# A change to a kernel

A Trainium2 kernel in raw Bass. Each change is traced through the code before it is run; then its result is given, and at the end why.

## The inputs

From the reference program:

~~~python
kernel_name = 'mk_conv_attn_hybrid_d4_conv_nchw512_r4_b388df'
~~~

The reference program's inputs, by name, type and shape:

~~~text
x: float32 [16, 128, 16, 16]
L0_conv_wq_r: float32 [128]
L0_conv_wv_r: float32 [64, 128]
L0_conv_w_up: float32 [128, 64]
L0_conv_wq_l: float32 [64, 128]
L0_conv_wv_l: float32 [64, 128]
L1_conv_W_fc: float32 [384, 128]
L1_conv_b_fc: float32 [384]
L1_conv_W_last: float32 [128, 128]
L1_conv_b_last: float32 [128]
L2_attn_Wq: float32 [128, 128]
L2_attn_Wk: float32 [128, 128]
L2_attn_Wv: float32 [128, 128]
L2_attn_Wo: float32 [128, 128]
L2_ffn_gate_weight: float32 [16, 128]
L2_ffn_w1: float32 [16, 512, 128]
L2_ffn_w2: float32 [16, 128, 512]
L3_attn_Wq: float32 [128, 128]
L3_attn_Wk: float32 [128, 128]
L3_attn_Wv: float32 [128, 128]
L3_attn_Wo: float32 [128, 128]
L3_attn_bo: float32 [128]
L3_ffn_Ws: float32 [128, 8]
L3_ffn_bs: float32 [8]
L3_ffn_W1: float32 [8, 128, 512]
L3_ffn_b1: float32 [8, 512]
L3_ffn_W2: float32 [8, 512, 128]
L3_ffn_b2: float32 [8, 128]
~~~

## The kernel

This version passes the check below. Parts that the changes do not touch are left out, as marked.

~~~python
import concourse.bass as bass
from concourse import mybir
from contextlib import ExitStack, contextmanager
FP32 = mybir.dt.float32
FP32R = mybir.dt.float32r
BF16 = mybir.dt.bfloat16
INT32 = mybir.dt.int32
UINT32 = mybir.dt.uint32
ALU = mybir.AluOpType
ACT = mybir.ActivationFunctionType
AX = mybir.AxisListType
C = 128
IMAGES, N = 16, 256
TOKENS = IMAGES * N
TILES = TOKENS // 128
H, D = 8, 16
# ... lines 17 to 21 left out
E2, K2 = 16, 2
# ... lines 23 to 28 left out
S2, S3 = slot_tiles(E2, K2), slot_tiles(E3, K3)
# ... lines 30 to 33 left out
        def sb(n, shape, dt=FP32):
            return ctx.enter_context(nc.sbuf_tensor(f"{name}_{n}", shape, dt))
# ... lines 36 to 51 left out
def spatial_gate(nc, x, x_in, w, xf, tokens, consts, ps):
    with stage(nc, "gate") as (sb, sem):
# ... lines 54 to 59 left out
        prob = sb("prob", [128, 2, 2, N])
        weighted = sb("weighted", [128, 2, 2, N])
# ... lines 62 to 83 left out
        prob_ready = sem("prob_ready")
# ... lines 85 to 97 left out
        tokens_ready = sem("tokens_ready")
        chained = sem("chained")
        with nc.Block() as block:
            @block.tensor
            def _(pe):
# ... lines 103 to 114 left out
                for m in range(IMAGES // 2):
                    pe.wait_ge(xn_ready, 2 * m + 2)
                    if m >= 2:
                        pe.wait_ge(prob_ready, m - 1)
# ... lines 119 to 136 left out
                def turn_out(m):
                    pe.wait_ge(out_ready, m + 1)
                    if m >= 2:
                        pe.wait_ge(tokens_ready, m - 1)
# ... lines 141 to 158 left out
            def _(act):
                act.wait_ge(var_ready, 1)
                nc.scalar.activation(square, dev, ACT.Sqrt).then_inc(std_ready, 1)
                for m in range(IMAGES // 2):
# ... lines 163 to 165 left out
                    for a in range(2):
                        b = 2 * m + a
                        last = nc.scalar.activation(prob[:, m % 2, a, :], ps[:, 1 + m % 2, a * N:(a + 1) * N], ACT.Exp,
                                                    bias=peak[:, b:b + 1], accum_out=total[:, b:b + 1])
                    last.then_inc(prob_ready, 1)
# ... lines 171 to 182 left out
                for m in range(IMAGES // 2 + 2):
# ... lines 184 to 189 left out
                    if m >= 2:
                        act.wait_ge(out_turned, m - 1)
                        nc.scalar.activation(tokens[:, 4 * m - 8:4 * m - 4, :].rearrange("p a c -> p (a c)"),
                                             ps[:, 5 + m % 2, :], ACT.Copy).then_inc(tokens_ready, 1)
            @block.gpsimd
            def _(pool):
                for m in range(IMAGES // 2):
                    pool.wait_ge(prob_ready, m + 1)
                    if m >= 2:
                        pool.wait_ge(pooled_part, m - 1)
                    nc.gpsimd.tensor_tensor(weighted[:, m % 2], prob[:, m % 2], xn[:, 2 * m:2 * m + 2, :],
# ... lines 201 to 210 left out
            def _(dve):
# ... lines 212 to 247 left out
                for m in range(IMAGES // 2 + 2):
# ... lines 249 to 253 left out
                    if m >= 2:
                        dve.wait_ge(weighted_ready, m - 1)
                        nc.vector.tensor_reduce(out=pooled[:, 2 * m - 4:2 * m - 2], in_=weighted[:, (m - 2) % 2],
                                                axis=AX.X, op=ALU.add).then_inc(pooled_part, 1)
                dve.wait_ge(prob_ready, IMAGES // 2)
# ... lines 259 to 296 left out
def attend(nc, xf, tokens, rows, weights, consts, q_bias, key_scales, v_bias, o_bias, pick, window_mask, gate, logits,
# ... lines 298 to 302 left out
    LAG = 5
    COUNT = 2 * IMAGES
    SLOTS = 4 * COUNT
    SCORE, KEY_SCORE, PROJECT, HEADS, TURN, MISC = 0, 2, 4, 5, 6, 7
    with stage(nc, "attend") as (sb, sem):
        query = sb("query", [128, 3, N])
        key = sb("key", [128, 3, 2, N])
# ... lines 310 to 317 stand in the diff
        normedT = sb("normedT", [128, 2, 128])
        stats = sb("stats", [128, 2, 2, 6])
# ... lines 320 to 328 left out
        odd_ready = sem("odd_ready")
        v_projected = sem("v_projected")
        vaug_ready = sem("vaug_ready")
# ... lines 332 to 336 left out
        maxT_ready = sem("maxT_ready")
        key_scored = sem("key_scored")
        prob_ready = sem("prob_ready")
        causal_kept = sem("causal_kept")
        masked = sem("masked")
        weighted = sem("weighted")
# ... lines 343 to 346 left out
        normed_turned = sem("normed_turned")
        normedT_ready = sem("normedT_ready")
        out_projected = sem("out_projected")
        tokens_ready = sem("tokens_ready")
# ... lines 351 to 358 left out
        logits_taken = sem("logits_taken")
        def runs(n):
            return 0 <= n < COUNT
        def windowed(n):
# ... lines 363 to 371 stand in the diff
            @block.gpsimd
            def _(pool):
                nc.gpsimd.memset(parts[:].bitcast(FP32), 0.0).then_inc(zeros_set, 1)
                nc.gpsimd.memset(vaug[:], 0.0).then_inc(zeros_set, 1)
                pool.wait_ge(zeros_set, 2)
                nc.gpsimd.memset(vaug[:, :, :, :, :, 16:17], 1.0).then_inc(zeros_set, 1)
# ... lines 378 to 381 left out
                                            o_bias[:, None, :].to_broadcast([128, 8, C]), ALU.add)\
                        .then_inc(bias_added, 1)
# ... lines 384 to 390 stand in the diff
                        .then_inc(causal_kept, 1)
                    pool.wait_ge(causal_kept, k + 1)
# ... lines 393 to 395 left out
                def normalise_rows(n):
# ... lines 397 to 402 left out
                    for a in range(2):
                        t = 2 * image(n) + a
# ... lines 405 to 414 stand in the diff
                def project(n):
                    if n >= 1:
                        pe.wait_ge(query_ready, n)
# ... lines 418 to 423 stand in the diff
                        mm = nc.tensor.matmul(ps[:, PROJECT, i * N:(i + 1) * N], weights[windowed(n)]["qk"][:, i, :],
# ... lines 425 to 434 stand in the diff
                    mm.then_inc(v_projected, 1)
                def score_pairs(s):
                    t = s - LAG
                    first, second = [], []
                    if s < SLOTS:
# ... lines 440 to 442 left out
                            pe.wait_ge(even_ready, n + 1)
                        if m == 2:
# ... lines 445 to 455 stand in the diff
                        rows = slice(32 * groups[i], 32 * groups[i] + 32)
                        a, from_, width, at = piece
                        return nc.tensor.matmul(ps[:, SCORE + i, at:at + width], query[rows, n % 3, a * 128:(a + 1) * 128],
                                                key[rows, n % 3, odd, from_:from_ + width], start=not windowed(n),
                                                stop=not windowed(n) or a == 1)
                    def less_maximum(i, block):
                        n, m = t // 4, t % 4
                        groups, odd = tiles(m)
                        rows = slice(32 * groups[i], 32 * groups[i] + 32)
                        b, from_, width, at = block
                        nc.tensor.matmul(ps[:, KEY_SCORE + i, at:at + width], pick[rows, odd, :],
                                         maxT[rows, n % 2, from_:from_ + width], start=True, stop=False)
                    def by_key(i, block):
                        n, m = t // 4, t % 4
                        groups, odd = tiles(m)
                        rows = slice(32 * groups[i], 32 * groups[i] + 32)
                        b, from_, width, at = block
                        return nc.tensor.matmul(ps[:, KEY_SCORE + i, at:at + width],
# ... lines 474 to 491 stand in the diff
                        pe.wait_ge(max_ready, s)
                    for i in range(2):
                        for c in range(0, 128, columns):
                            nc.tensor.matmul(ps[c:c + columns, SCORE + i, 0:384], window_mask[:, 0:128][:, c:c + columns],
# ... lines 496 to 502 stand in the diff
                def weigh(n, g):
                    if g == 0:
                        pe.wait_ge(vaug_ready, n + 1)
                        if n >= 1:
                            pe.wait_ge(heads_ready, n)
                    if windowed(n):
                        pe.wait_ge(masked, 4 * (n - IMAGES) + 2 * g + 2)
                    else:
                        pe.wait_ge(prob_ready, 4 * n + 2 * g + 2)
# ... lines 512 to 519 stand in the diff
                    pe.wait_ge(heads_ready, n + 1)
                    if n >= 1:
                        pe.wait_ge(normedT_ready, n)
                    if n >= 3:
                        pe.wait_ge(rowsT_ready, n - 2)
                    for g in range(2):
                        for a in range(2):
                            mm = nc.tensor.transpose(ps[:, TURN, (2 * g + a) * 128:(2 * g + a + 1) * 128],
                                                     heads[:, g, a, :], ident)
                    mm.then_inc(heads_turned, 1)
                def turn_normed(n):
# ... lines 531 to 533 left out
                    mm.then_inc(normed_turned, 1)
                def project_out(n):
                    pe.wait_ge(normedT_ready, n + 1)
                    pe.wait_ge(odd_ready, min(n + 5, COUNT))
# ... lines 538 to 544 stand in the diff
                    pe.wait_ge(rows_ready, n + 1)
                    pe.wait_ge(normed_ready, min(2 * n + 6, 2 * COUNT))
                    for a in range(2):
                        mm = nc.tensor.transpose(ps[:, TURN, N + a * 128:N + (a + 1) * 128],
                                                 rows[:, 2 * image(n) + a, 0:C], ident)
                    mm.then_inc(rows_turned, 1)
# ... lines 551 to 591 stand in the diff
            def _(act):
                def take_query(n):
                    act.wait_ge(qk_projected, n + 1)
                    if n >= 3:
                        act.wait_ge(key_scored, 8 * n - 16)
                    if not windowed(n):
                        took = nc.scalar.activation(query[:, n % 3, :], ps[:, PROJECT, 0:N], ACT.Identity,
                                                    bias=q_bias[:, 0:1])
                    else:
                        took = nc.scalar.activation(query[:, n % 3, :], ps[:, PROJECT, 0:N], ACT.Copy)
                    took.then_inc(query_ready, 1)
                def take_even(n):
                    key_scale = key_scales[:, windowed(n)]
                    nc.scalar.activation(key[:, n % 3, 0, :], ps[:, PROJECT, N:2 * N], ACT.Identity,
                                         scale=key_scale[:, 0:1], bias=key_scale[:, 2:3]).then_inc(even_ready, 1)
                def take_max(n):
                    act.wait_ge(max_turned, n + 1)
                    if n >= 2:
                        act.wait_ge(key_scored, 8 * (n - 1))
# ... lines 611 to 620 stand in the diff
                    if n >= 1:
                        act.wait_ge(heads_turned, n)
                    nc.scalar.activation(heads[:].rearrange("p g a n -> p (g a n)"), ps[:, HEADS, :],
                                         ACT.Copy).then_inc(heads_ready, 1)
                def take_normed(n):
                    act.wait_ge(normed_turned, n + 1)
                    if n >= 1:
                        act.wait_ge(out_projected, n)
                    nc.scalar.activation(normedT[:].rearrange("p a n -> p (a n)"), ps[:, TURN, 0:N],
# ... lines 630 to 635 stand in the diff
                        if n >= IMAGES + 2:
                            act.wait_ge(logits_done, n - IMAGES - 1)
                        out = rowsT[:, n % 2, :]
# ... lines 639 to 661 stand in the diff
                    dve.wait_ge(even_ready, n + 1)
                    key_scale = key_scales[:, windowed(n)]
                    nc.vector.tensor_scalar(key[:, n % 3, 1, :], ps[:, PROJECT, N:2 * N], key_scale[:, 1:2],
# ... lines 665 to 677 stand in the diff
                            last = nc.vector.tensor_tensor(
                                out, got, v_bias[:].rearrange("p (r g d) -> p g r d", g=2, d=D), ALU.add)
                    last.then_inc(vaug_ready, 1)
                def maximum(s):
                    (r, _), odd = tiles(s % 4)
                    dve.wait_ge(scored, 2 * s + 2)
                    width = 192 if windowed(s // 4) else 256
                    last = nc.vector.tensor_reduce(out=negmax[:, s // 4 % 2, :, r:r + 2, odd].rearrange("p a r -> p r a"),
                                                   in_=ps[:, SCORE:SCORE + 2, 0:2 * width].rearrange(
# ... lines 687 to 701 left out
                def normalise(n):
                    dve.wait_ge(heads_turned, n + 1)
                    turned = ps[:, TURN, :].rearrange("p (g a r d) -> p g a r d", g=2, a=2, r=4)
                    nc.vector.reciprocal(recip[:], turned[:, :, :, :, 16].rearrange("p g a r -> p (g a r)"))\
                        .then_inc(recip_ready, 1)
                    dve.wait_ge(recip_ready, n + 1)
                    if n >= 1:
                        dve.wait_ge(normed_turned, n)
                    for a in range(2):
                        nc.vector.tensor_tensor(
                            normed[:, a].rearrange("p (r g d) -> p g r d", g=2, d=D), turned[:, :, a, :, 0:16],
                            recip[:].rearrange("p (g a r) -> p g a r", g=2, a=2)[:, :, a, :, None]
                            .to_broadcast([128, 2, 4, 16]), ALU.mult).then_inc(normed_ready, 1)
                def add_out(n):
                    dve.wait_ge(out_projected, n + 1)
# ... lines 717 to 723 stand in the diff
                    for a in range(2):
                        last = nc.vector.bn_stats(stats[:, n % 2, a, :], tokens[:, 2 * image(n) + a, :])
                    last.then_inc(stats_ready, 1)
                    dve.wait_ge(stats_ready, n + 1)
                    if n >= 2:
                        dve.wait_ge(rows_ready, n - 1)
                    for a in range(2):
                        last = nc.vector.bn_aggr(spread[:, n % 2, a, :], stats[:, n % 2, a, :])
                    last.then_inc(spread_ready, 1)
                def take_logits(n):
# ... lines 734 to 762 stand in the diff
              "linear": None}[mode]
    blocks = {"softmax": [(0, 0, 256, 0), (1, 0, 256, 256)], "window": [(0, 0, 192, 0), (1, 128, 128, 192)],
              "linear": [(0, 0, 256, 0), (1, 128, 128, 256)]}[mode]
    WIDE = sum(m for _, _, m, _ in blocks)
    ROOM = 384 if mode == "window" else WIDE
    LAG = 6
    with stage(nc, mode) as (sb, sem):
# ... lines 770 to 774 left out
        vaug = sb("vaug", [128, 2, 2, H, 32])
        prob = sb("prob", [128, H, ROOM])
# ... lines 777 to 779 left out
        normedT = sb("normedT", [128, 2, 128])
# ... lines 781 to 793 left out
        vaug_ready = sem("vaug_ready")
# ... lines 795 to 801 left out
        maxT_ready = sem("maxT_ready")
        key_scored = sem("key_scored")
        prob_ready = sem("prob_ready")
        causal_kept = sem("causal_kept")
        masked = sem("masked")
        weighted = sem("weighted")
# ... lines 808 to 811 left out
        normed_turned = sem("normed_turned")
        normedT_ready = sem("normedT_ready")
        out_projected = sem("out_projected")
        tokens_ready = sem("tokens_ready")
        SCORE, KEY_SCORE, HEADS, MISC = 2, 4, 6, 7
        VALUES, OUTPUT = (MISC, MISC) if softmax else (2, 3)
# ... lines 818 to 831 left out
        AT = {
            "softmax": {
                "project": 1, "high": 1, "low": 2, "spread": (4, 5, 5, 7), "queries": (4, 6), "keys": (5, 7),
                "project_v": 0, "values": 0, "weigh": (3, 7), "take_heads": 6, "turn_heads": 2, "normalise": 2,
                "turn_normed": 4, "take_normed": 5, "project_out": 7, "add_out": 7,
            },
            "window": {
                "project": 1, "high": 1, "low": 2, "spread": (4, 5, 6, 7), "queries": (4, 6), "keys": (5, 7),
                "project_v": 0, "values": 1, "weigh": (3, 7), "take_heads": 7, "turn_heads": 2, "normalise": 3,
                "turn_normed": 5, "take_normed": 5, "project_out": 7, "add_out": 7,
            },
            "linear": {
                "project": 1, "high": 0, "low": 2, "spread": (4, 5, 6, 7), "queries": (4, 6), "keys": (5, 7),
                "project_v": 0, "values": 0, "weigh": (3, 6), "take_heads": 7, "turn_heads": 1, "normalise": 1,
                "turn_normed": 5, "take_normed": 5, "project_out": 7, "add_out": 7,
            },
        }[mode]
        def runs(n):
            return not isinstance(n, int) or 0 <= n < IMAGES
        def after(n, images):
            return not isinstance(n, int) or n >= images
        def lagging(n, u, k):
            return (n, u, k - LAG) if k >= LAG else (n - 1, 1 - u, k + H - LAG)
        with nc.Block() as block:
            @block.gpsimd
            def _(pool):
                if softmax:
                    nc.gpsimd.memset(parts[:].bitcast(FP32), 0.0).then_inc(zeros_set, 1)
                nc.gpsimd.memset(vaug[:], 0.0).then_inc(zeros_set, 1)
                pool.wait_ge(zeros_set, 2 if softmax else 1)
                nc.gpsimd.memset(vaug[:, :, :, :, 16:17], 1.0).then_inc(zeros_set, 1)
# ... lines 863 to 867 left out
                def keep_window(n, u, k):
                    pool.wait_ge(prob_ready, 8 * n + k + 1)
                    both = prob[:, k - 1:k + 1, :].rearrange("p h (b n) -> p h b n", b=2)
                    causal, window = both[:, :, :, 0:128], both[:, :, :, 64:192]
# ... lines 872 to 882 left out
                if mode == "window":
                    nc.gpsimd.memset(prob[:, :, WIDE:], 0.0).then_inc(zeros_set, 1)
# ... lines 885 to 899 left out
            def _(pe):
# ... lines 901 to 924 left out
                def project_v(n, u):
                    pe.wait_ge(xs_ready[u], 8 * n + 16 - 8 * u)
                    if softmax and after(n, 2):
                        pe.wait_ge(tokens_ready, n - 1)
                    if after(n, 1):
                        pe.wait_ge(vaug_ready, n)
                    for a in range(2):
                        mm = nc.tensor.matmul(ps[:, VALUES, a * 128:(a + 1) * 128], xs[:, u, a * 128:(a + 1) * 128],
                                              w["v"][:], start=True, stop=True)
                    mm.then_inc(v_projected, 1)
# ... lines 935 to 938 left out
                def score(n, u, k):
                    stacks(n, k)
                    if k == 3 and after(n, 1):
                        pe.wait_ge(maxT_ready, 2 * n)
                    if k == 7:
                        pe.wait_ge(maxT_ready, 2 * n + 1)
# ... lines 945 to 953 left out
                    for a, first, m, at in pieces:
# ... lines 955 to 967 left out
                def key_score(n, u, k):
                    stacks(n, k)
                    if softmax and k % 4 == 0:
                        pe.wait_ge(maxT_ready, 2 * n + k // 4 + 1)
                    if after(n, 1) or k >= 2:
                        pe.wait_ge(prob_ready, 8 * n + k - 1)
                    rows = slice(64 * (k % 2), 64 * (k % 2) + 64)
                    q, key = stack[rows, u, k // 2, :], stack[rows, u, 4 + k // 2, :]
                    bank = ps[:, KEY_SCORE + k % 2, :]
                    for b, first, m, at in blocks:
# ... lines 978 to 984 left out
                def weigh(n, u, g):
                    if g == 0:
                        pe.wait_ge(vaug_ready, n + 1)
# ... lines 988 to 991 left out
                    else:
                        pe.wait_ge(prob_ready, 8 * n + 4 * g + 4)
# ... lines 994 to 998 left out
                    for b, first, m, at, start, stop in products:
                        for h in range(4):
                            c = g * N + first
                            mm = nc.tensor.matmul(ps[32 * h:32 * h + 32, HEADS, c:c + m],
                                                  vaug[:, u, b, 4 * g + h, :],
                                                  prob[:, 4 * g + h, at:at + m], start=start, stop=stop,
                                                  skip_group_check=mode == "window")
                    mm.then_inc(weighted, 1)
                def turn_heads(n):
                    pe.wait_ge(heads_ready, n + 1)
                    if softmax:
                        pe.wait_ge(vaug_ready, IMAGES if isinstance(n, int) and n == IMAGES - 1 else n + 2)
                        if after(n, 1):
                            pe.wait_ge(tokens_ready, n)
                    elif after(n, 1):
                        pe.wait_ge(normedT_ready, n)
                    for g in range(2):
                        for a in range(2):
                            mm = nc.tensor.transpose(ps[:, MISC, (2 * g + a) * 128:(2 * g + a + 1) * 128],
                                                     heads[:, g, a, :], ident[:])
                    mm.then_inc(heads_turned, 1)
                def turn_normed(n):
                    pe.wait_ge(normed_ready, 2 * n + 2)
                    for a in range(2):
                        mm = nc.tensor.transpose(ps[:, MISC, a * 128:(a + 1) * 128],
                                                 normed[:, a].rearrange("p g h d -> p (g h d)"), ident[:])
                    mm.then_inc(normed_turned, 1)
                def project_out(n):
                    pe.wait_ge(normedT_ready, n + 1)
                    if not softmax and after(n, 1):
                        pe.wait_ge(tokens_ready, n)
                    for a in range(2):
                        mm = nc.tensor.matmul(ps[:, OUTPUT, a * 128:(a + 1) * 128], normedT[:, a, :], w["o"][:],
                                              start=True, stop=True)
                    mm.then_inc(out_projected, 1)
# ... lines 1034 to 1036 left out
                def step(n, u):
                    for k in range(H):
# ... lines 1039 to 1042 left out
                        if k == AT["project_v"] and runs(n - 1):
                            project_v(n - 1, 1 - u)
# ... lines 1045 to 1048 left out
                        if k == AT["turn_heads"] and runs(n - 2):
# ... lines 1050 to 1067 left out
            def _(act):
# ... lines 1069 to 1093 left out
                def take_max(n, g):
                    act.wait_ge(max_turned, 2 * n + g + 1)
                    if after(n, 1):
                        act.wait_ge(key_scored, 8 * n + 4 * g - 4)
                    nc.scalar.activation(maxT[:, g, :], ps[:, SCORE + max_bank[g], 0:N],
                                         ACT.Copy).then_inc(maxT_ready, 1)
                def exponential(n, u, k):
                    act.wait_ge(key_scored, 8 * n + k + 1)
                    if after(n, 1):
                        act.wait_ge(weighted, 2 * n + k // 4 - 1)
                    nc.scalar.activation(prob[:, k, 0:WIDE], ps[:, KEY_SCORE + k % 2, 0:WIDE],
                                         ACT.Exp).then_inc(prob_ready, 1)
                def take_heads(n):
                    act.wait_ge(weighted, 2 * n + 2)
                    if after(n, 1):
                        act.wait_ge(heads_turned, n)
                    nc.scalar.activation(heads[:].rearrange("p g a n -> p (g a n)"), ps[:, HEADS, :],
                                         ACT.Copy).then_inc(heads_ready, 1)
                def take_normed(n):
                    act.wait_ge(normed_turned, n + 1)
                    if after(n, 1):
                        act.wait_ge(out_projected, n)
# ... lines 1116 to 1143 left out
            def _(dve):
# ... lines 1145 to 1171 left out
                def take_values(n, u):
# ... lines 1173 to 1175 left out
                    if after(n, 2):
                        dve.wait_ge(weighted, 2 * n - 2)
                    for a in range(2):
                        out = vaug[:, u, a, :, 0:16]
                        got = ps[:, VALUES, a * 128:(a + 1) * 128].rearrange("p (h d) -> p h d", d=D)
# ... lines 1181 to 1185 left out
                    last.then_inc(vaug_ready, 1)
# ... lines 1187 to 1199 left out
                def split_max(n, g):
# ... lines 1201 to 1205 left out
                    both = negmax[:, g, :, None, :].to_broadcast([128, 2, 2, 4])
                    high_part, low_part = parts[:, g, :, :, 0:4], parts[:, g, :, :, 4:8]
                    if mode == "softmax":
                        nc.vector.tensor_copy(high_part, both).then_inc(high_max, 1)
# ... lines 1210 to 1212 left out
                    else:
                        nc.vector.tensor_scalar(high_part, both, -1.0, None, ALU.mult).then_inc(high_max, 1)
# ... lines 1215 to 1220 left out
                def causal(n, u, k):
                    dve.wait_ge(key_scored, 8 * n + k + 1)
                    if after(n, 1):
                        dve.wait_ge(weighted, 2 * n + k // 4 - 1)
                    nc.vector.tensor_tensor(prob[:, k, :], ps[:, KEY_SCORE + k % 2, 0:WIDE],
                                            mask["keep"][:], ALU.mult).then_inc(prob_ready, 1)
                def normalise(n):
                    dve.wait_ge(heads_turned, n + 1)
                    turned = ps[:, MISC, :].rearrange("p (g a h d) -> p g a h d", g=2, a=2, h=4)
                    for g in range(2):
                        nc.vector.reciprocal(recip[:, g], turned[:, g, :, :, 16]).then_inc(recip_ready, 1)
                    dve.wait_ge(recip_ready, 2 * n + 2)
                    if after(n, 1):
                        dve.wait_ge(normed_turned, n)
                    for a in range(2):
                        nc.vector.tensor_tensor(
                            normed[:, a], turned[:, :, a, :, 0:16],
                            recip[:, :, a, :, None].to_broadcast([128, 2, 4, 16]), ALU.mult).then_inc(normed_ready, 1)
                def add_out(n):
                    dve.wait_ge(out_projected, n + 1)
                    if o_bias is not None and not after(n, 1):
                        dve.wait_ge(bias_added, TILES // 8)
                    at = tokens[:, bass.ds(2 * n, 2), :]
                    nc.vector.tensor_tensor(at, at, ps[:, OUTPUT, 0:N].rearrange("p (a c) -> p a c", a=2),
                                            ALU.add).then_inc(tokens_ready, 1)
# ... lines 1246 to 1273 left out
def layer_norm(nc, name, tokens, normed, xf, ident, ps, gate=None):
    CHUNK = 8 if gate is None else 4
    CHUNKS = TILES // CHUNK
    with stage(nc, name) as (sb, sem):
# ... lines 1278 to 1288 left out
        with nc.Block() as block:
            @block.vector
            def _(dve):
# ... lines 1292 to 1316 left out
                def normalise(c):
                    dve.wait_ge(scale_ready, c + 1)
                    for t in range(c * CHUNK, (c + 1) * CHUNK, 2):
                        last = nc.vector.tensor_scalar(normed[:, t, :], tokens[:, t, :], mean[:, t:t + 1],
                                                       rstd[:, t:t + 1], ALU.subtract, ALU.mult)
                    last.then_inc(dve_normed, 1)
# ... lines 1323 to 1392 left out
def route(nc, name, experts, taken, tiles, given, bias, consts, normed, slots, position, tile_expert, weight, counts,
          tile_choice, ps, beside=None):
    with stage(nc, name) as (sb, sem):
        wide = [128, TILES, experts]
# ... lines 1397 to 1409 left out
        width = slots.shape[1]
# ... lines 1411 to 1423 left out
        with nc.Block() as block:
# ... lines 1425 to 1428 left out
                nc.tensor.matmul(ps[:, 0, 0:TILES * experts], consts["before"][:], flat, start=True,
                                 stop=True).then_inc(counted, 1)
# ... lines 1431 to 1445 left out
            def _(sp):
                sp.wait_ge(zero_set, 2 if width > C else 1)
# ... lines 1448 to 1465 left out
            def _(dve):
                link = link_on(dve, chained)
                got = ps[:, 7, 0:TILES * experts].rearrange("p (t e) -> p t e", e=experts)
# ... lines 1469 to 1565 left out
        at = s * 128 if isinstance(s, int) else sp.snap(s * 128)
# ... lines 1567 to 1596 left out
        mm = nc.tensor.matmul(ps[:, bank + r % 2, c * 128:(c + 1) * 128], own[:, r % ring, c * 128:(c + 1) * 128],
                              xT[:, r % 4, :], start=True, stop=True)
    mm.then_inc(up_done, 1)
def expert_sums(nc, slots, tile_expert, w1T, partial, consts, ps):
    with stage(nc, "sums") as (sb, sem):
# ... lines 1602 to 1608 left out
        TURN, UP = 0, 2
# ... lines 1610 to 1658 left out
def mix_means(nc, partial, tile_choice, w2, inverse, weight, tokens, consts, ps):
    PARTS = TILES * E2 // 128
    PER = 128 // E2
    with stage(nc, "mix") as (sb, sem):
# ... lines 1663 to 1674 left out
        with nc.Block() as block:
# ... lines 1676 to 1715 left out
            def _(dve):
# ... lines 1717 to 1729 left out
                dve.wait_ge(product_done, E2)
# ... lines 1731 to 1743 left out
def expert_outputs(nc, slots, outputs, tile_expert, experts, b1_rows, consts, ps):
    with stage(nc, "expert") as (sb, sem):
# ... lines 1746 to 1750 left out
        before = sb("before", [128, 2, F])
# ... lines 1752 to 1760 left out
        TURN, UP, DOWN, BIAS = 0, 2, 4, 6
# ... lines 1762 to 1897 left out
def build(nc, a, out):
    with ExitStack() as ctx:
        def sb(name, shape, dt=FP32, into=ctx):
            return into.enter_context(nc.sbuf_tensor(name, shape, dt))
        def sem(name):
            return ctx.enter_context(nc.semaphore(name))
        ps = ctx.enter_context(nc.psum_tensor("ps", [128, 8, 512], FP32))
# ... lines 1905 to 1909 left out
        consts, at = {}, 0
        for k, width in CONSTS.items():
# ... lines 1912 to 1938 left out
        slots = nc.dram_tensor("slots", (S2 * 128, C), FP32, kind="Internal").ap()
# ... lines 1940 to 1951 left out
        with ExitStack() as prep:
# ... lines 1953 to 1965 left out
            with nc.Block() as block:
# ... lines 1967 to 1997 left out
                def _(pe):
# ... lines 1999 to 2005 left out
                    nc.tensor.transpose(ps[:, 3, 0:E2], raw_gate[:], consts["ident"][0:E2, 0:E2]).then_inc(turned, 1)
# ... lines 2007 to 2087 left out
def constants():
# ... lines 2089 to 2091 left out
    by_query = [row + 128 * i - column for i in range(2)]
    by_key = [column - (row + 128 * i) for i in range(2)]
    def blocks(first, second):
# ... lines 2095 to 2138 left out
~~~

## The check

Each version is built for the chip and then run in the instruction-level simulator with its race detector on. The run must end, and the outputs must be finite and agree with the reference within bounds. A version can fail by a data race, a semaphore race, a deadlock, NaN or inf, wrong values, a read of memory that it has not written, or a refusal by the build. The simulator fills memory that was never written with NaN and refuses most reads of bytes that still belong to an earlier tile.

## Change 1, to the kernel above

~~~diff
--- before.py
+++ after.py
@@ -310,8 +310,8 @@
         negmax = sb("negmax", [128, 2, 2, 4, 2])
         parts = sb("parts", [128, 2, 128], FP32R)
         maxT = sb("maxT", [128, 2, N], FP32R)
-        vaug = sb("vaug", [128, 2, 2, 2, 4, 32])
-        prob = sb("prob", [128, 4, 2 * 512])
+        vaug = sb("vaug", [128, 3, 2, 2, 4, 32])
+        prob = sb("prob", [128, 2, 4, 2 * 512])
         heads = sb("heads", [128, 2, 2, 128])
         recip = sb("recip", [128, 16])
         normed = sb("normed", [128, 2, 128])
@@ -363,9 +363,9 @@
             return n >= IMAGES
         def image(n):
             return n % IMAGES
-        def of_pair(m, in_window):
-            room = 384 if in_window else 512
-            return prob[:, m, 0:2 * room].rearrange("p (h n) -> p h n", h=2)
+        def of_pair(n, m):
+            room = 384 if windowed(n) else 512
+            return prob[:, n % 2, m, 0:2 * room].rearrange("p (h n) -> p h n", h=2)
         def tiles(m):
             return (2 * (m % 2), 2 * (m % 2) + 1), m // 2
         with nc.Block() as block:
@@ -384,7 +384,7 @@
                 def keep_window(t):
                     k = t - 4 * IMAGES
                     pool.wait_ge(prob_ready, t + 1)
-                    both = prob[:, t % 4, 0:768].rearrange("p (h b n) -> p h b n", h=2, b=2)
+                    both = prob[:, t // 4 % 2, t % 4, 0:768].rearrange("p (h b n) -> p h b n", h=2, b=2)
                     causal, recent = both[:, :, :, 0:128], both[:, :, :, 64:192]
                     nc.gpsimd.affine_select(out=causal, in_=causal, pattern=[[0, 2], [0, 2], [1, 128]], base=0,
                                             channel_multiplier=-1, compare_op=ALU.is_ge, fill=0.0)\
@@ -405,10 +405,10 @@
                         last = nc.gpsimd.tensor_scalar(rows[:, t, 0:C], tokens[:, t, :], spread[:, n % 2, a, 0:1],
                                                        rstd[:, n % 2, a:a + 1], ALU.subtract, ALU.mult)
                     last.then_inc(rows_ready, 1)
-                for s in range(4 * (COUNT + 6)):
+                for s in range(4 * (COUNT + 7)):
                     if 4 * IMAGES <= s - LAG < SLOTS:
                         keep_window(s - LAG)
-                    if s % 4 == 1 and runs(s // 4 - 4):
+                    if s % 4 == 3 and runs(s // 4 - 4):
                         normalise_rows(s // 4 - 4)
             @block.tensor
             def _(pe):
@@ -418,6 +418,7 @@
                         pe.wait_ge(odd_ready, n)
                     if windowed(n):
                         pe.wait_ge(rowsT_ready, n - IMAGES + 1)
+                        pe.wait_ge(vaug_ready, n)
                     if n >= 5:
                         pe.wait_ge(tokens_ready, n - 4)
                     for i in range(2):
@@ -425,10 +426,11 @@
                                               xf[:, image(n) * N:(image(n) + 1) * N], start=True, stop=True)
                     mm.then_inc(qk_projected, 1)
                 def project_v(n):
-                    if n >= 1:
-                        pe.wait_ge(maxT_ready, n)
+                    pe.wait_ge(odd_ready, n + 1)
+                    if n >= 5:
+                        pe.wait_ge(tokens_ready, n - 4)
                     for a in range(2):
-                        mm = nc.tensor.matmul(ps[:, MISC, a * 128:(a + 1) * 128],
+                        mm = nc.tensor.matmul(ps[:, PROJECT, a * 128:(a + 1) * 128],
                                               xf[:, image(n) * N + a * 128:image(n) * N + (a + 1) * 128],
                                               weights[windowed(n)]["v"][:],
                                               start=True, stop=True)
@@ -445,11 +447,6 @@
                             pe.wait_ge(odd_ready, n + 1)
                         if s >= 1 and not windowed(n):
                             pe.wait_ge(max_ready, s)
-                    if t >= 0:
-                        if t % 4 == 0:
-                            pe.wait_ge(maxT_ready, t // 4 + 1)
-                        if t >= 1:
-                            pe.wait_ge(prob_ready, t)
                     def by_query(i, piece):
                         n, m = s // 4, s % 4
                         groups, odd = tiles(m)
@@ -474,18 +471,23 @@
                                                 key[rows, n % 3, odd, b * 128:(b + 1) * 128],
                                                 query[rows, n % 3, from_:from_ + width], start=False, stop=True)
                     pieces, blocks = PIECES[windowed(s // 4)], BLOCKS[windowed(t // 4)]
-                    for r in range(2):
-                        if t >= 0:
+                    if s < SLOTS:
+                        for piece in pieces:
                             for i in range(2):
-                                less_maximum(i, blocks[r])
-                        for i in range(2):
-                            if s < SLOTS:
-                                mm = by_query(i, pieces[r])
-                                if r == 1:
+                                mm = by_query(i, piece)
+                                if piece == pieces[1]:
                                     mm.then_inc(scored, 1)
-                            if t >= 0:
-                                mm = by_key(i, blocks[r])
-                                if r == 1:
+                    if t >= 0:
+                        if t % 4 == 0:
+                            pe.wait_ge(maxT_ready, t // 4 + 1)
+                        if t >= 1:
+                            pe.wait_ge(prob_ready, t)
+                        for block in blocks:
+                            for i in range(2):
+                                less_maximum(i, block)
+                            for i in range(2):
+                                mm = by_key(i, block)
+                                if block == blocks[1]:
                                     mm.then_inc(key_scored, 1)
                 def mask_scores(s, columns):
                     if s >= 1:
@@ -496,7 +498,8 @@
                                              window_mask[:, 128:512], start=True, stop=False)
                 def turn_max(n):
                     pe.wait_ge(parts_ready, n + 1)
-                    pe.wait_ge(vaug_ready, n + 1)
+                    if n - 6 >= IMAGES:
+                        pe.wait_ge(logits_taken, n - 5 - IMAGES)
                     for a in range(2):
                         mm = nc.tensor.transpose(ps[:, MISC, a * 128:(a + 1) * 128], parts[:, a].bitcast(FP32), ident)
                     mm.then_inc(max_turned, 1)
@@ -512,8 +515,8 @@
                     for b, from_, width, at in BLOCKS[windowed(n)]:
                         for r in range(4):
                             c = g * N + from_
-                            mm = nc.tensor.matmul(ps[32 * r:32 * r + 32, HEADS, c:c + width], vaug[:, n % 2, b, g, r, :],
-                                                  of_pair(2 * g + r // 2, windowed(n))[:, r % 2, at:at + width], start=b == 0,
+                            mm = nc.tensor.matmul(ps[32 * r:32 * r + 32, HEADS, c:c + width], vaug[:, n % 3, b, g, r, :],
+                                                  of_pair(n, 2 * g + r // 2)[:, r % 2, at:at + width], start=b == 0,
                                                   stop=b == 1, skip_group_check=windowed(n))
                     mm.then_inc(weighted, 1)
                 def turn_heads(n):
@@ -538,7 +541,7 @@
                     if n >= 1:
                         pe.wait_ge(tokens_ready, n)
                     for a in range(2):
-                        mm = nc.tensor.matmul(ps[:, PROJECT, a * 128:(a + 1) * 128], normedT[:, a, :],
+                        mm = nc.tensor.matmul(ps[:, PROJECT, N + a * 128:N + (a + 1) * 128], normedT[:, a, :],
                                               weights[windowed(n)]["o"][:], start=True, stop=True)
                     mm.then_inc(out_projected, 1)
                 def turn_rows(n):
@@ -551,41 +554,41 @@
                 def gate_logits(n):
                     k = n - IMAGES
                     pe.wait_ge(rowsT_ready, n + 1)
-                    pe.wait_ge(maxT_ready, min(n + 5, COUNT))
+                    pe.wait_ge(maxT_ready, min(n + 6, COUNT))
                     if k >= 1:
                         pe.wait_ge(logits_taken, k)
                     for a in range(2):
-                        mm = nc.tensor.matmul(ps[:, MISC, N + a * E2:N + (a + 1) * E2],
+                        mm = nc.tensor.matmul(ps[:, MISC, a * E2:(a + 1) * E2],
                                               rowsT[:, k % 2, a * 128:(a + 1) * 128], gate[:, :], start=True,
                                               stop=True)
                     mm.then_inc(logits_done, 1)
                 project(0)
-                for s in range(4 * (COUNT + 6)):
+                for s in range(4 * (COUNT + 7)):
                     n, j = s // 4, s % 4
                     if s < SLOTS + LAG:
                         score_pairs(s)
                     if j == 0:
                         if runs(n - 1):
                             turn_max(n - 1)
+                        if runs(n):
+                            project_v(n)
+                        if runs(n - 4):
+                            project_out(n - 4)
+                        if runs(n - 3):
+                            turn_heads(n - 3)
+                    if j == 1 and runs(n - 2):
+                        weigh(n - 2, 0)
+                    if j == 2:
                         if runs(n + 1):
                             project(n + 1)
+                        if runs(n - 6) and windowed(n - 6):
+                            gate_logits(n - 6)
                         if runs(n - 5):
                             turn_rows(n - 5)
                         if runs(n - 3):
                             turn_normed(n - 3)
-                    if j == 1 and runs(n - 2):
+                    if j == 3 and runs(n - 2):
                         weigh(n - 2, 1)
-                    if j == 2:
-                        if runs(n):
-                            project_v(n)
-                        if runs(n - 5) and windowed(n - 5):
-                            gate_logits(n - 5)
-                        if runs(n - 3):
-                            project_out(n - 3)
-                        if runs(n - 2):
-                            turn_heads(n - 2)
-                    if j == 3 and runs(n - 1):
-                        weigh(n - 1, 0)
                     if s + 1 < SLOTS and windowed((s + 1) // 4):
                         mask_scores(s + 1, 32 if j % 2 else 128)
             @block.scalar
@@ -611,10 +614,10 @@
                     nc.scalar.activation(maxT[:, n % 2, :], ps[:, MISC, 0:N], ACT.Copy).then_inc(maxT_ready, 1)
                 def exponential(t):
                     act.wait_ge(key_scored, 2 * t + 2)
-                    if t >= 4:
-                        act.wait_ge(weighted, 2 * (t // 4 - 1) + t % 4 // 2 + 1)
+                    if t >= 8:
+                        act.wait_ge(weighted, 2 * (t // 4 - 2) + t % 4 // 2 + 1)
                     wide = WIDE[windowed(t // 4)]
-                    nc.scalar.activation(of_pair(t % 4, windowed(t // 4))[:, :, 0:wide], ps[:, KEY_SCORE:KEY_SCORE + 2, 0:wide],
+                    nc.scalar.activation(of_pair(t // 4, t % 4)[:, :, 0:wide], ps[:, KEY_SCORE:KEY_SCORE + 2, 0:wide],
                                          ACT.Exp).then_inc(prob_ready, 1)
                 def take_heads(n):
                     act.wait_ge(weighted, 2 * n + 2)
@@ -630,6 +633,7 @@
                                          ACT.Copy).then_inc(normedT_ready, 1)
                 def take_rows(n):
                     act.wait_ge(rows_turned, n + 1)
+                    act.wait_ge(normed_turned, min(n + 3, COUNT))
                     if not windowed(n):
                         out = xf[:, n * N:(n + 1) * N]
                     else:
@@ -639,23 +643,22 @@
                     nc.scalar.activation(out, ps[:, TURN, N:2 * N], ACT.Copy).then_inc(rowsT_ready, 1)
                 take_query(0)
                 take_even(0)
-                for s in range(4 * (COUNT + 6)):
+                for s in range(4 * (COUNT + 7)):
                     n, j = s // 4, s % 4
-                    if j == 1:
+                    if j == 0 and runs(n - 3):
+                        take_heads(n - 3)
+                    if j == 3 and runs(n + 1):
+                        take_query(n + 1)
+                        take_even(n + 1)
+                    if 0 <= s - LAG < SLOTS:
+                        exponential(s - LAG)
+                    if j == 0 and runs(n - 1):
+                        take_max(n - 1)
+                    if j == 3:
+                        if runs(n - 5):
+                            take_rows(n - 5)
                         if runs(n - 3):
                             take_normed(n - 3)
-                        if runs(n - 5):
-                            take_rows(n - 5)
-                    if j == 2 and runs(n - 2):
-                        take_heads(n - 2)
-                    if 0 <= s - LAG < SLOTS:
-                        exponential(s - LAG)
-                    if j == 0:
-                        if runs(n - 1):
-                            take_max(n - 1)
-                        if runs(n + 1):
-                            take_query(n + 1)
-                            take_even(n + 1)
             @block.vector
             def _(dve):
                 def take_odd(n):
@@ -665,13 +668,15 @@
                                             key_scale[:, 3:4], ALU.mult, ALU.add).then_inc(odd_ready, 1)
                 def take_values(n):
                     dve.wait_ge(v_projected, n + 1)
+                    if n >= 4:
+                        dve.wait_ge(out_projected, n - 3)
                     if n == 0:
                         dve.wait_ge(zeros_set, 3)
-                    if n >= 2:
-                        dve.wait_ge(weighted, 2 * n - 2)
+                    if n >= 3:
+                        dve.wait_ge(weighted, 2 * n - 4)
                     for a in range(2):
-                        out = vaug[:, n % 2, a, :, :, 0:16]
-                        got = ps[:, MISC, a * 128:(a + 1) * 128].rearrange("p (r g d) -> p g r d", g=2, d=D)
+                        out = vaug[:, n % 3, a, :, :, 0:16]
+                        got = ps[:, PROJECT, a * 128:(a + 1) * 128].rearrange("p (r g d) -> p g r d", g=2, d=D)
                         if windowed(n):
                             last = nc.vector.tensor_copy(out, got)
                         else:
@@ -717,7 +722,7 @@
                     if n == 0:
                         dve.wait_ge(bias_added, TILES // 8)
                     at = tokens[:, 2 * image(n):2 * image(n) + 2, :]
-                    nc.vector.tensor_tensor(at, at, ps[:, PROJECT, 0:N].rearrange("p (a c) -> p a c", a=2),
+                    nc.vector.tensor_tensor(at, at, ps[:, PROJECT, N:2 * N].rearrange("p (a c) -> p a c", a=2),
                                             ALU.add).then_inc(tokens_ready, 1)
                 def measure_rows(n):
                     dve.wait_ge(tokens_ready, n + 1)
@@ -734,29 +739,29 @@
                     k = n - IMAGES
                     dve.wait_ge(logits_done, k + 1)
                     nc.vector.tensor_copy(logits[:, 2 * k:2 * k + 2, :],
-                                          ps[:, MISC, N:N + 2 * E2].rearrange("p (a e) -> p a e", a=2))\
+                                          ps[:, MISC, 0:2 * E2].rearrange("p (a e) -> p a e", a=2))\
                         .then_inc(logits_taken, 1)
                 take_odd(0)
-                for s in range(4 * (COUNT + 6)):
+                for s in range(4 * (COUNT + 7)):
                     n, j = s // 4, s % 4
                     if s < SLOTS:
                         maximum(s)
                         if j == 3:
                             split_max(n)
-                    if j == 0 and runs(n - 4):
-                        measure_rows(n - 4)
-                    if j == 1 and runs(n + 1):
-                        take_odd(n + 1)
-                    if j == 2:
-                        if runs(n - 5) and windowed(n - 5):
-                            take_logits(n - 5)
+                    if j == 0:
                         if runs(n):
                             take_values(n)
-                        if runs(n - 3):
-                            add_out(n - 3)
+                        if runs(n - 4):
+                            add_out(n - 4)
+                    if j == 1 and runs(n - 3):
+                        normalise(n - 3)
+                    if j == 2 and runs(n - 4):
+                        measure_rows(n - 4)
                     if j == 3:
-                        if runs(n - 2):
-                            normalise(n - 2)
+                        if runs(n + 1):
+                            take_odd(n + 1)
+                        if runs(n - 6) and windowed(n - 6):
+                            take_logits(n - 6)
 def attention(nc, mode, src, tokens, w, ident, q_bias, v_bias, o_bias, spread_rows, pick, mask, ps):
     softmax = mode != "linear"
     pieces = {"softmax": [(0, 0, 256, 0), (1, 0, 256, 256)], "window": [(0, 0, 128, 0), (1, 64, 192, 128)],
~~~

### Trace

1. The hunks, in order.
 - `vaug` gets three slots (4 to 6 KiB a partition) and `prob` two (16 to 32 KiB).
 - `of_pair(n, m)` and `keep_window` index `prob` by image parity.
 - The loops run to `COUNT + 7`; `normalise_rows` moves to j=3.
 - `project` gains `vaug_ready, n` for windowed images.
 - `project_v` moves from MISC to PROJECT 0:256, waiting on `odd_ready` and `tokens_ready`.
 - `score_pairs` issues by_query first, then waits, then by_key.
 - `turn_max` trades its `vaug_ready` wait for `logits_taken`.
 - `weigh` takes the new slots; `project_out` moves to PROJECT 256:512; `gate_logits` moves to MISC 0:32.
 - The PE, ACT and DVE schedules are reordered.
 - `exponential`, `take_rows`, `take_values`, `add_out` and `take_logits` follow these moves.

2. Space and names. The growth is 18 KiB a partition in one stage; the total cannot be formed from the printed lines. `for block in blocks` is local to `score_pairs`, so the decorators on the outer `block` are untouched. The rank of `vaug` is unchanged, so the `16:17` memset covers all three slots. No new operand puts GpSimd on PSUM.

3. PROJECT bank, loop n. PE j=0 issues `project_v(n)` after `odd_ready, n+1`; `take_odd(n)` itself waits `even_ready`, and ACT runs `take_query(n)` before `take_even(n)`, so all readers of the old contents are done. Then `project_out(n-4)` writes 256:512. Could DVE read 0:256 meanwhile? The Trainium skill on PSUM says two engines in one bank and quadrant collide even at disjoint columns. `take_values(n)` waits `out_projected, n-3`, the count `project_out(n-4)` gives: at n=4 it is 1, at n=31 it is 28. For n≥5 `project_v` waits `tokens_ready, n-4`, so `add_out(n-5)` has finished. At n=32 `project_out(28)` waits tokens_ready 28, which is `add_out(27)`, queued on DVE after `take_values(31)`. Ordered.

4. Does `project(n')`, at j=2 of loop n'-1, overwrite 0:256 before `take_values(n'-1)` has read it? Windowed images wait `vaug_ready, n'`. For n'=5..15, `tokens_ready, n'-4` is `add_out(n'-5)`, queued behind that `take_values` on DVE. For n'=1..4 neither wait exists. PE, however, has passed `score_pairs(4n+2)` first, and `pe.wait_ge(max_ready, s)` there requires `maximum(4n+1)`, which DVE issues after `take_values(n)` at s=4n. For n'=1: max_ready 2 means maximum(1), after take_values(0). The skill calls the VectorE queue strict FIFO, so this is closed by the retained `max_ready` line.

5. MISC bank. `turn_max(n-1)` no longer waits for vaug, but values have left MISC. Against `take_max(n-2)`: in loop n-1, j=1, t=4(n-2), PE waited `maxT_ready, n-1`. Against `take_logits`: the first gate_logits(16) is in loop 22; turn_max(22) in loop 23 waits `logits_taken, 1`, exactly that one. `gate_logits(n-6)` waits `maxT_ready, min(n, 32)`, that is take_max(n-1), whose transpose came at j=0 of this loop. At loops 33 to 37 the value is 32. All three users are serialised.

6. TURN bank. In loop n: turn_heads(n-3) at j=0; normalise(n-3) on DVE; then turn_rows(n-5) and turn_normed(n-3) at j=2. `turn_rows` waits normed_ready 2(n-5)+6 = 2(n-2), so normalise(n-3) is done. Could `take_rows(n-5)` read while turn_normed writes? The added `normed_turned, min(n+3, COUNT)` with argument n-5 gives n-2, which turn_normed(n-3) reaches; the tail clamps at 32. The next turn_heads(n-2) waits normedT_ready n-2 and rowsT_ready n-4, both readers. In loops 35 and 36 no turn_heads runs, but project_out(31) at j=0 of loop 35 waits normedT_ready 32, and gate_logits(29) and gate_logits(30) precede turn_rows and wait rowsT_ready 30 and 31. The bank stays single-user.

7. `prob` slots. `exponential(t)` for t≥8 waits weighted 2(t//4-2)+t%4//2+1. For t=8 this is 1, weigh(0,0), which reads pairs 0 and 1; for t=11 it is 2, weigh(0,1). For windowed t=64, image 16 overwrites image 14's slot 0 after weighted 29, which is weigh(14,0). `keep_window`'s `recent` spans columns 320:384 of each head, possibly past the exponent's width. Both parity slots were filled in full by softmax images 14 and 15, so those bytes are written and finite. The mask output is waited for through `masked`.

8. `vaug` slots. take_values(n) writes n%3 after weighted 2n-4 = 2(n-3)+2, the end of weigh(n-3,1); n=3 gives 2, n=31 gives 58. weigh uses the same n%3 after vaug_ready n+1. Three images cannot alias.

9. Scoring groups. In KEY_SCORE bank i, block 0 finishes its less_maximum and by_key pair before block 1's `start=True` clears the bank's bits, so no open sum is lost. By-query writes come before the prob_ready wait, but that wait protects only KEY_SCORE; SCORE keeps `max_ready` (in the windowed case through `mask_scores`, whose printed half begins with `if s >= 1`; its wait line is left out). Two increments per s remain for both `scored` and `key_scored`.

10. Deadlock, a middle loop n. PE s=4n needs prob_ready 4n-5 and odd_ready n+1, from ACT and DVE work at s≤4n-1. ACT j=0 take_heads(n-3) needs weigh(n-3,1), at j=3 of loop n-1. project_out(n-4) needs take_normed(n-4), ACT j=3 of n-1. DVE j=0 take_values needs project_out(n-4), already issued. ACT j=3 take_query(n+1) needs project(n+1) at PE j=2 and key_scored 8(n-1), given at s=4n. turn_rows(n-5) needs Pool's normalise_rows(n-5) at j=3 of n-1, after measure_rows at j=2. take_rows(n-5) waits logits_done n-22, given in loop n-1. Every edge points back.

11. Last trips: weigh(31) in loop 33, turn_heads(31) in 34, project_out(31), add_out and normalise_rows in 35, turn_rows(31) in 36, gate_logits(31) and take_logits in 37. Loops run to n=38, so nothing is dropped.

12. The riskiest new access is project(1..4) overwriting PROJECT 0:256 without a `vaug_ready` wait; `pe.wait_ge(max_ready, s)` closes it through DVE order. No fault was met; residual doubt lies in the left-out lines of `split_max`, `normalise_rows` and the space total. A pass is forecast.

Verdict before the run: it passes the check (chance of passing: 84 in 100).

### Result

The version passed the check. It also gave the right result on a Trainium2 chip.

## Why change 1 passed

A near version failed with a data race:

~~~text
PsumBankConflict: PSUM bank conflict (core 0): Activation READ(ps) and the earlier PE WRITE(ps) both use PSUM bank 6, partitions 0-31, and nothing orders them: the earlier instruction is PE instruction #2958 and engine Activation is only synchronized with PE instructions through #2956.
Prior Instruction I-5050 :  PE Matmult out=[dt.float32@ps_set+3200:[[4096, 128], [1, 128]]] in=[dt.float32@const_all_set:[[1033, 128], [1, 128]], dt.float32@attend_normed_set+128:[[256, 128], [1, 128]]] start_tensor_calc=True stop_tensor_calc=True is_transpose=True tile_size=(128, 128) tile_position=(0, 0)  update:S[attend_normed_turned]++1
[cut]
~~~

From that version to this one:

~~~diff
--- before.py
+++ after.py
@@ -634,4 +634,5 @@
                 def take_rows(n):
                     act.wait_ge(rows_turned, n + 1)
+                    act.wait_ge(normed_turned, min(n + 3, COUNT))
                     if not windowed(n):
                         out = xf[:, n * N:(n + 1) * N]
~~~

The weakest place is PSUM bank 6, `TURN`. At `j == 2`, PE issues `turn_rows(n - 5)` into columns 256 to 511, then `turn_normed(n - 3)` into columns 0 to 255. ACT now runs `take_rows(n - 5)` before `take_normed(n - 3)`.

`rows_turned` covers only the first pair of transposes, so without more ACT could read while PE still writes the second pair. The columns are disjoint, but the Trainium skill's PSUM page says two engines on one bank and quadrant collide anyway.

`act.wait_ge(normed_turned, min(n + 3, COUNT))`, called with n-5, waits for n-2: the count that `turn_normed(n - 3)` reaches. It holds at 32 in the tail.

The near version lacks only that line. Its message names a PE transpose that updates `attend_normed_turned` at `ps_set+3200`, which is 6*512+128: the second `turn_normed` half. ACT was synchronized only through #2956, and the write was #2958. The reader is likely `take_rows`, since `take_normed` waits on that very semaphore.

In the kernel before the change, `take_normed(n - 3)` stood ahead of `take_rows(n - 5)` on ACT, so its wait on `normed_turned` gave this protection. The reordering removed it and the added line restores it.

The trace in hindsight. The forecast was right. Step 6 decided it: it asked whether `take_rows(n-5)` could read during `turn_normed(n-3)` and closed it with the `normed_turned` line, count n-2, clamped at 32.

Step 9 is false where it says of `mask_scores` "its wait line is left out": `pe.wait_ge(max_ready, s)` is printed there under `if s >= 1:`.

Step 4 leaned on the increment of `max_ready`, which is left out. Step 12 ranked PROJECT as riskiest; the near version shows that `TURN` is a place where one missing line fails. The pass settles the doubts about the space total and the left-out lines for the check, and the chip gave the right result.

To carry over. When a reordering makes an engine read one half of a PSUM bank before it takes the other half, check that its wait also covers the other engine's later writes to that bank, or that those writes wait for the read, since disjoint columns do not prevent a collision.
